# A change to a kernel

A Trainium2 kernel in raw Bass. Each change is traced through the code before it is run; then its result is given, and at the end why.

## The inputs

From the reference program:

~~~python
kernel_name = 'mk_gnn_resnorm_d4_gnn_r64_20ba9a'
~~~

The reference program's inputs, by name, type and shape:

~~~text
x: float32 [50000, 128]
src: int32 [25000]
dst: int32 [25000]
edge_attr_50: float32 [25000, 50]
edge_weight: float32 [25000]
L0_gnn_W_pre: float32 [128, 128]
L0_gnn_b_pre: float32 [128]
L0_gnn_W1: float32 [128, 128]
L0_gnn_b1: float32 [128]
L0_gnn_W2: float32 [128, 128]
L0_gnn_b2: float32 [128]
L0_gnn_gamma: float32 [128]
L0_gnn_beta: float32 [128]
L1_gnn_W: float32 [128, 128]
L1_gnn_b: float32 [128]
L1_gnn_gamma: float32 [128]
L1_gnn_beta: float32 [128]
L2_gnn_W_n2m: float32 [128, 64]
L2_gnn_W_edge: float32 [50, 64]
L2_gnn_W_q: float32 [64, 64]
L2_gnn_b_q: float32 [64]
L2_gnn_W_k: float32 [64, 64]
L2_gnn_b_k: float32 [64]
L2_gnn_W_v: float32 [64, 64]
L2_gnn_b_v: float32 [64]
L2_gnn_W_e: float32 [64, 64]
L2_gnn_W_skip: float32 [64, 64]
L2_gnn_b_skip: float32 [64]
L2_gnn_W_beta: float32 [192, 1]
L2_gnn_W_m2n: float32 [64, 128]
L3_gnn_W1: float32 [128, 128]
L3_gnn_b1: float32 [128]
L3_gnn_W2: float32 [128, 128]
L3_gnn_b2: float32 [128]
~~~

## The kernel

This version passes the check below. Parts that the changes do not touch are left out, as marked.

~~~python
from contextlib import ExitStack
import concourse.bass as bass
from concourse import mybir
from concourse.alu_op_type import AluOpType as ALU
F32, BF16, I32 = mybir.dt.float32, mybir.dt.bfloat16, mybir.dt.int32
ACT = mybir.ActivationFunctionType
P = 128
N, E, D = 50000, 25000, 128
R, M, H = 50, 64, 4
C = M // H
EPS = 1e-5
G = 8
NB = -(-N // (P * G))
NPAD = NB * P * G
COLS = NB * G
LAST = N - (NB - 1) * P * G
LASTP = LAST // G
assert LAST % G == 0 and G == 8 and NPAD > N
ET = -(-E // P)
T = 4
EB = ET // T
EPAD = ET * P
assert ET % T == 0 and EB == NB
W = T * P
EROW = 256
ER = EPAD // EROW
AHEAD = 2
FAR = float(1 << 17)
BIG = 1e30
class Batch:
    def __init__(self, i, unroll, c):
        self.i, self.unroll, self.c, self.n = i, unroll, c, i * unroll + c
    def slot(self, m):
        return self.c % m
    def turn(self, m):
        return self.i * (self.unroll // m) + self.c // m
    def is_last(self, n):
        return isinstance(self.n, int) and self.n == n - 1
def pipeline(eng, n, unroll, depth, body):
    head = unroll * (-(-(depth + 2) // unroll))
    rounds = (n - head) // unroll
    def peeled(s):
        return lambda k: Batch(0, unroll, s - k) if 0 <= s - k < n else None
    for s in range(head):
        body(peeled(s))
    with eng.Fori(0, rounds) as i:
        for u in range(unroll):
            body(lambda k, u=u: Batch(i, unroll, head + u - k))
    for s in range(head + unroll * rounds, n + depth):
        body(peeled(s))
def after(eng, sem, b, lag=0, per=1, n=None):
    value = per * (b.n + 1 - lag)
    if isinstance(value, int):
        if value <= 0:
            return
        value = value if n is None else min(value, per * n)
    eng.wait_ge(sem, value)
def landed(eng, sems, b, per):
    eng.wait_ge(sems[b.slot(len(sems))], per * (b.turn(len(sems)) + 1))
def freed(eng, sems, b, per):
    value = per * b.turn(len(sems))
    if not (isinstance(value, int) and value == 0):
        eng.wait_ge(sems[b.slot(len(sems))], value)
def all_landed(eng, sems, n, per):
    for s in range(len(sems)):
        eng.wait_ge(sems[s], per * ((n + len(sems) - 1 - s) // len(sems)))
class Steps:
    def __init__(self, eng, sem, per):
        self.eng, self.sem, self.per = eng, sem, per
    def start(self, batch):
        self.batch, self.k = batch, 0
    def made(self, instruction):
        instruction.then_inc(self.sem, 1)
        self.k += 1
        self.eng.wait_ge(self.sem, self.batch * self.per + self.k)
    def end(self):
        assert self.k == self.per, (self.k, self.per)
def pass_semaphores(nc, ctx, prefix):
    made = []
    def sem(name):
        made.append(nc.alloc_semaphore(prefix + name))
        return made[-1]
    def clear():
        nc.clear_and_free_semaphores(made)
        nc.all_engine_barrier()
    ctx.callback(clear)
    return sem
def carry(eng, sem):
    eng.sem_inc(sem, 1)
def over_tiles(row, tiles=G):
    return row.unsqueeze(1).broadcast_to([P, tiles, row.shape[-1]])
def over_width(cols, width=D):
    return cols.unsqueeze(2).broadcast_to([P, cols.shape[-1], width])
def table_rows(table, batch, width=D):
    return table[bass.ds(batch * (P * G), P * G), :].rearrange("(p k) d -> p (k d)", p=P)
def flat(tile):
    return tile.rearrange("p k d -> p (k d)")
def node_stats(dve, steps, z, stats, sums, diff):
    for t in range(G):
        last = dve.bn_stats(stats[:, t, :], z[:, t, :])
    steps.made(last)
    dve.tensor_tensor(sums, stats[:, :, 1:3], stats[:, :, 4:6], ALU.add)
    steps.made(dve.tensor_tensor(diff, stats[:, :, 1], stats[:, :, 4], ALU.subtract))
    steps.made(dve.scalar_tensor_tensor(diff, diff, 0.25, diff, ALU.mult, ALU.mult))
    return dve.scalar_tensor_tensor(sums[:, :, 1], sums[:, :, 1], 1.0 / D, diff, ALU.mult, ALU.add)
class NodeInput:
    def __init__(self, sem, n_tables, slots, reads_x=False):
        self.sems = [sem(f"loaded{i}") for i in range(slots)]
        self.per, self.reads_x = 16 * n_tables, reads_x
    def landed(self, eng, b):
        s, turn = b.slot(len(self.sems)), b.turn(len(self.sems))
        more = 16 if self.reads_x and b.is_last(NB) else 0
        eng.wait_ge(self.sems[s], self.per * (turn + 1) + more)
    def load(self, sp, tile, table, b, width=D):
        sem = self.sems[b.slot(len(self.sems))]
        if table.shape[0] == NPAD or not b.is_last(NB):
            sp.dma_start(flat(tile), table_rows(table, b.n, width)).then_inc(sem, 16)
            return
        rest = table[(NB - 1) * P * G:N, :].rearrange("(p k) d -> p (k d)", k=G)
        sp.dma_start(flat(tile[0:96]), rest[0:96]).then_inc(sem, 16)
        sp.dma_start(flat(tile[96:LASTP]), rest[96:LASTP]).then_inc(sem, 16)
def prepare(nc, k, a):
    with ExitStack() as ctx:
        sb = lambda name, shape, dt=F32: ctx.enter_context(nc.sbuf_tensor(name, shape, dt))
        ps = lambda name, shape: ctx.enter_context(nc.psum_tensor(name, shape, F32))
        sem = pass_semaphores(nc, ctx, "")
        idx_loaded, w_loaded, zero_made, ident_made = sem("idx_loaded"), sem("w_loaded"), sem("zero_made"), sem("ident_made")
        rows_made, turned, cols_made = sem("rows_made"), sem("turned"), sem("cols_made")
        keep_stored, keep_loaded, dve_steps = sem("keep_stored"), sem("keep_loaded"), sem("dve_steps")
# ... lines 130 to 133 left out
        part = sb("part", [ER, EROW], I32)
# ... lines 135 to 137 left out
        keep_r = sb("keep_r", [ER, EROW], BF16)
# ... lines 139 to 156 left out
        block = ctx.enter_context(nc.Block())
        @block.sync
        def _(sp):
            ext = a["dst_ext"]
            sp.dma_start(dst_i[:, 1:EROW + 1], ext[1:EPAD + 1].rearrange("(r c) -> r c", c=EROW)).then_inc(idx_loaded, 16)
            sp.dma_start(dst_i[:, 0:1], ext[0:EPAD].rearrange("(r c) -> r c", c=EROW)[:, 0:1],
                         allow_slow_non_contiguous=True).then_inc(idx_loaded, 16)
            sp.dma_start(dst_i[:, EROW + 1:EROW + 2], ext[2:EPAD + 2].rearrange("(r c) -> r c", c=EROW)[:, EROW - 1:EROW],
                         allow_slow_non_contiguous=True).then_inc(idx_loaded, 16)
            sp.dma_start(src_i[:], a["src"].rearrange("(r c) -> r c", c=EROW)).then_inc(idx_loaded, 16)
            sp.dma_start(rows[:, 3, :], a["edge_weight"].rearrange("(r c) -> r c", c=EROW)).then_inc(idx_loaded, 16)
            sp.wait_ge(zero_made, 1)
            for s in range(0, NB, 7):
                sp.dma_start(k["agg"][s * P * G:(s + 7) * P * G, :].rearrange("(b p k) d -> p b (k d)", p=P, k=G),
                             k["zero"][:].unsqueeze(1).broadcast_to([P, 7, G * D])).then_inc(k["agg_zeroed"], 16)
            sp.wait_ge(rows_made, 1)
            sp.dma_start(k["keep_dram"].rearrange("(r c) -> r c", c=EROW), keep_r[:]).then_inc(keep_stored, 16)
            sp.wait_ge(keep_stored, 16)
            sp.dma_start(k["keep"][:], k["keep_dram"].partition_broadcast(P)).then_inc(keep_loaded, 16)
            sp.wait_ge(keep_loaded, 16)
            for s in range(0, NB, 7):
                sp.dma_start(k["agg_m"][s * P * G:(s + 7) * P * G, :].rearrange("(b p k) d -> p b (k d)", p=P, k=G),
                             k["zero"][:, 0:G * M].unsqueeze(1).broadcast_to([P, 7, G * M])).then_inc(k["agg_m_zeroed"], 16)
        weights = [(k["w_pre"], a["L0_gnn_W_pre"]), (k["w1"], a["L0_gnn_W1"]), (k["w2"], a["L0_gnn_W2"]), (k["w_l1"], a["L1_gnn_W"]),
                   (k["w_m2n"][0:M, :], a["L2_gnn_W_m2n"]), (k["w_m2n"][M:2 * M, :], a["L2_gnn_W_m2n"]), (k["w1_l3"], a["L3_gnn_W1"]), (k["w2_l3"], a["L3_gnn_W2"]),
                   (wn2m, a["L2_gnn_W_n2m"]), (wedge, a["L2_gnn_W_edge"]), (we, a["L2_gnn_W_e"]), (wskip, a["L2_gnn_W_skip"]),
                   (wqkv[:, 0, :], a["L2_gnn_W_q"]), (wqkv[:, 1, :], a["L2_gnn_W_v"]), (wqkv[:, 2, :], a["L2_gnn_W_k"]),
                   (wbeta, a["L2_gnn_W_beta"].rearrange("(j m) o -> m (j o)", m=M))]
        columns = [(k["b_pre_c"], a["L0_gnn_b_pre"]), (k["b1_c"], a["L0_gnn_b1"]), (bskip_c, a["L2_gnn_b_skip"])]
        wide = [(k["b2_r"], a["L0_gnn_b2"]), (k["gamma0_r"], a["L0_gnn_gamma"]), (k["beta0_r"], a["L0_gnn_beta"]), (k["b_pre_r"], a["L0_gnn_b_pre"]),
                (k["b_l1_r"], a["L1_gnn_b"]), (k["gamma1_r"], a["L1_gnn_gamma"]), (k["beta1_r"], a["L1_gnn_beta"]), (k["b1_l3_r"], a["L3_gnn_b1"]), (k["b2_l3_r"], a["L3_gnn_b2"])]
        n_weights = len(weights) + len(columns) + 1 + 2
        @block.scalar
        def _(act):
            with nc.allow_non_contiguous_dma(reason="vectors of a few hundred bytes, once"):
                for tile, source in weights:
                    act.dma_start(tile if isinstance(tile, bass.AP) else tile[:], source).then_inc(w_loaded, 16)
                for tile, source in columns:
                    act.dma_start(tile[:], source.unsqueeze(1)).then_inc(w_loaded, 16)
                act.wait_ge(const_made, 1)
                act.dma_start(k["b_q"][M:2 * M, :], a["L2_gnn_b_q"].unsqueeze(1)).then_inc(w_loaded, 16)
                act.dma_start(k["w_ev"][R:R + 1, 0:M], a["L2_gnn_b_v"].unsqueeze(0)).then_inc(w_loaded, 16)
                act.dma_start(k["w_ev"][R:R + 1, M:2 * M], a["L2_gnn_b_k"].unsqueeze(0)).then_inc(w_loaded, 16)
                for tile, source in wide:
                    act.dma_start(tile[:], source.partition_broadcast(P)).then_inc(wide_loaded, 16)
            act.wait_ge(w_loaded, 16 * n_weights)
            act.wait_ge(wide_loaded, 16 * len(wide))
        @block.gpsimd
        def _(pool):
            pool.memset(k["zero"][:], 0.0).then_inc(zero_made, 1)
            pool.memset(k["ident"][:], 0.0).then_inc(pool_steps, 1)
            pool.wait_ge(pool_steps, 1)
            pool.affine_select(out=k["ident"][:], in_=k["ident"][:], compare_op=ALU.not_equal, fill=1.0, base=0,
                               pattern=[[-1, P]], channel_multiplier=1).then_inc(ident_made, 1)
            pool.iota(ind[:], pattern=[[1, COLS]], base=0, channel_multiplier=0).then_inc(ident_made, 1)
            pool.memset(k["head_sum"][:], 1.0).then_inc(pool_steps, 1)
            pool.wait_ge(pool_steps, 2)
            pool.affine_select(out=k["head_sum"][:], in_=k["head_sum"][:], compare_op=ALU.is_ge, fill=0.0, base=-M,
# ... lines 215 to 229 left out
        def bias_parts(dve, steps, out, row):
            w = row.shape[-1]
            steps.made(dve.tensor_copy(bias_hi[:, 0:w], row))
            steps.made(dve.tensor_tensor(bias_a[:, 0:w], row, bias_hi[:, 0:w], ALU.subtract))
            steps.made(dve.tensor_copy(bias_mid[:, 0:w], bias_a[:, 0:w]))
            steps.made(dve.tensor_tensor(bias_a[:, 0:w], bias_a[:, 0:w], bias_mid[:, 0:w], ALU.subtract))
            steps.made(dve.tensor_scalar(bias_b[:, 0:w], bias_hi[:, 0:w], k["ident"][:, 0:1], None, ALU.mult))
            steps.made(dve.scalar_tensor_tensor(bias_b[:, 0:w], bias_mid[:, 0:w], k["ident"][:, 1:2], bias_b[:, 0:w], ALU.mult, ALU.add))
            steps.made(dve.scalar_tensor_tensor(out, over_tiles(bias_a[:, 0:w], 4), k["ident"][:, 2:3], over_tiles(bias_b[:, 0:w], 4),
                                                ALU.mult, ALU.add))
        tables = [k["src_lo"], k["src_hi"], k["src_c"], k["weight_c"], k["dst_lo"], k["dst_hi"], k["last_c"]]
        @block.vector
        def _(dve):
# ... lines 243 to 248 left out
            dve.memset(k["ones_b"][:], 1.0)
            dve.wait_ge(idx_loaded, 16 * 5)
            for at, ids in ((0, src_i[:]), (4, dst_i[:, 1:EROW + 1])):
                steps.made(dve.tensor_scalar(part[:], ids, 3, P - 1, ALU.logical_shift_right, ALU.bitwise_and))
# ... lines 253 to 258 left out
            steps.made(dve.tensor_copy(dst_f[:], dst_i[:]))
            dve.tensor_tensor(keep_r[:], dst_f[:, 1:EROW + 1], dst_f[:, 0:EROW], ALU.is_equal).then_inc(rows_made, 1)
            steps.made(dve.tensor_tensor(rows[:, 6, :], dst_f[:, 1:EROW + 1], dst_f[:, 2:EROW + 2], ALU.is_equal))
            dve.scalar_tensor_tensor(rows[:, 6, :], rows[:, 6, :], FAR, dst_f[:, 1:EROW + 1], ALU.mult, ALU.add).then_inc(rows_made, 1)
            dve.wait_ge(ident_made, 5)
            dve.tensor_copy(k["count_iota"][:], ind[:])
# ... lines 265 to 282 left out
            dve.tensor_copy(lhs[0:M, 1, :], bskip_c[:].broadcast_to([M, P]))
            dve.tensor_copy(lhs[0:M, 2, :], wsum[:].broadcast_to([M, P])).then_inc(mul_ready, 1)
            dve.wait_ge(mul_done, 1)
            dve.tensor_copy(n2m_t[:], mm[0][0:M, 0:P])
# ... lines 287 to 304 left out
        def _(pe):
            pe.wait_ge(ident_made, 5)
            pe.wait_ge(rows_made, 2)
            sources = [rows[:, i, :] for i in range(7)] + [dst_f[:, 1:EROW + 1]]
            for n, source in enumerate(sources):
# ... lines 310 to 330 left out
def scatter_rows(pool, table, rows, indices, landed):
    for t in range(T):
        pool.indirect_dma_start(table, bass.IndirectOffsetOnAxis(indices[:, t:t + 1], 0), rows[:, t, :], None,
                                bounds_check=NPAD - 1, oob_is_err=False).then_inc(landed, 16)
def gather_rows(pool, rows, table, indices, landed):
    for t in range(T):
        pool.indirect_dma_start(rows[:, t, :], None, table,
                                bass.IndirectOffsetOnAxis(indices[:, t:t + 1], 0)).then_inc(landed, 16)
def edges_layer0(nc, k, a):
    with ExitStack() as ctx:
        sb = lambda name, shape, dt=F32: ctx.enter_context(nc.sbuf_tensor(name, shape, dt))
        ps = lambda name, shape: ctx.enter_context(nc.psum_tensor(name, shape, F32))
        sem = pass_semaphores(nc, ctx, "")
        index_ready, sindex_ready, turned, xt_ready, h_done, h_ready = map(sem, ("e0_index", "e0_sindex", "e0_turned", "e0_xt", "e0_h_done", "e0_h"))
        summed, r_done, r_ready, out_done, out_ready = map(sem, ("e0_summed", "e0_r_done", "e0_r", "e0_out_done", "e0_out"))
# ... lines 346 to 352 left out
        xt, hs, agg, r1, out = (sb(x, [P, 2, W]) for x in ("xt", "hs", "aggs", "r1", "e0_rows_out"))
# ... lines 354 to 360 left out
        DEPTH = 4
        @block.gpsimd
        def _(pool):
            pool.memset(agg[:, 1, W - 1:W], 0.0).then_inc(const, 1)
            pool.memset(zero_b[:], 0.0).then_inc(const, 1)
            def step(at):
                if b := at(1):
                    s = b.slot(2)
                    after(pool, index_ready, b)
                    after(pool, turned, b, lag=2)
                    carry(pool, issued)
                    gather_rows(pool, rows[:, s], a["x"], gi[:, s], gathered[s])
                if b := at(4):
                    s = b.slot(2)
                    after(pool, sindex_ready, b)
                    after(pool, out_ready, b)
                    pool.wait_ge(k["agg_zeroed"], 16 * (NB // 7))
                    carry(pool, issued)
                    scatter_rows(pool, k["agg"], out[:, s].rearrange("p (t d) -> p t d", t=T), si[:, s], scattered[s])
            pipeline(pool, EB, 2, DEPTH, step)
            all_landed(pool, scattered, EB, 16 * T)
        @block.tensor
        def _(pe):
            pe.wait_ge(const, 2)
            for c in range(2):
                pe.matmul(p_count[c][:, 0:COLS], zero_b[:, 0:P], zero_b[:], start=True, stop=False)
            def step(at):
                if b := at(3):
                    s = b.slot(2)
                    after(pe, summed, b)
                    after(pe, r_ready, b, lag=1)
                    pe.matmul(p_r[:], k["w1"][:], agg[:, s, :], start=True, stop=True).then_inc(r_done, 1)
                if b := at(2):
                    s = b.slot(2)
# ... lines 395 to 424 left out
        def _(act):
            def step(at):
# ... lines 427 to 431 left out
                if b := at(3):
                    s = b.slot(2)
                    after(act, r_done, b)
                    after(act, out_done, b, lag=2)
                    act.activation(r1[:, s, :], p_r[:], ACT.Relu, bias=k["b1_c"][:]).then_inc(r_ready, 1)
                if b := at(2):
                    s = b.slot(2)
                    after(act, h_done, b)
                    after(act, summed, b, lag=2)
                    act.activation(hs[:, s, :], p_h[:], ACT.Identity, bias=k["b_pre_c"][:]).then_inc(h_ready, 1)
            pipeline(act, EB, 2, DEPTH, step)
            act.wait_ge(deg_ready, 1)
            act.activation(k["dinv_src"][:], deg[:, 0, :], ACT.Sqrt)
            act.activation(k["dinv_dst"][:], deg[:, 1, :], ACT.Sqrt).then_inc(deg_root, 1)
        @block.vector
        def _(dve):
            out_steps_ = Steps(dve, out_steps, 1)
            dve.wait_ge(const, 1)
            def step(at):
                if b := at(0):
                    s = b.slot(2)
                    freed(dve, gathered, b, 16 * T)
                    dve.tensor_copy(gi[:, s, :], k["gather_i"][:, bass.ds(b.n * T, T)]).then_inc(index_ready, 1)
                if b := at(3):
                    s = b.slot(2)
                    freed(dve, scattered, b, 16 * T)
                    dve.tensor_copy(si[:, s, :], k["scatter_i"][:, bass.ds(b.n * T, T)]).then_inc(sindex_ready, 1)
                if b := at(2):
                    s = b.slot(2)
# ... lines 461 to 463 left out
                    dve.tensor_tensor_scan(agg[:, s, :], k["keep"][:, bass.ds(b.n * W, W)], hs[:, s, :],
                                           agg[:, 1 - s, W - 1:W], ALU.mult, ALU.add).then_inc(summed, 1)
                if b := at(3):
                    s = b.slot(2)
# ... lines 468 to 472 left out
                    dve.scalar_tensor_tensor(tiles(out[:, s, :]), tiles(out[:, s, :]), 0.0, over_tiles(k["none0_r"][:], T),
                                             ALU.max, ALU.subtract).then_inc(out_ready, 1)
                if b := at(0):
                    s = b.slot(2)
# ... lines 477 to 487 left out
            dve.reciprocal(k["dinv_src"][:], k["dinv_src"][:]).then_inc(degree_steps, 1)
            dve.reciprocal(k["dinv_dst"][:], k["dinv_dst"][:]).then_inc(degree_steps, 1)
            dve.wait_ge(degree_steps, 2)
            dve.tensor_tensor(k["sum_w"][:], k["dinv_src"][:], k["valid"][:], ALU.mult).then_inc(degree_steps, 1)
            dve.wait_ge(degree_steps, 3)
            dve.tensor_tensor(k["square_w"][:], k["sum_w"][:], k["sum_w"][:], ALU.mult)
def edges_sum(nc, k, name, source, weighted, with_residual=False):
    with ExitStack() as ctx:
        sb = lambda n, shape, dt=F32: ctx.enter_context(nc.sbuf_tensor(name + n, shape, dt))
        ps = lambda n, shape: ctx.enter_context(nc.psum_tensor(name + n, shape, F32))
        sem = pass_semaphores(nc, ctx, name)
        index_ready, sindex_ready, scaled, turned, summed, back, out_ready, const = map(
            sem, ("index", "sindex", "scaled", "turned", "summed", "back", "out_ready", "const"))
# ... lines 501 to 505 left out
        agg, out = sb("sums", [P, 2, W]), sb("out", [P, 2, W])
# ... lines 507 to 513 left out
        DEPTH = 4
        @block.sync
        def _(sp):
            def step(at):
                if b := at(0):
                    s = b.slot(2)
                    freed(sp, part_stored, b, 16)
                    nodes.load(sp, x[:, s], k["x3"], b)
                    nodes.load(sp, part[:, s], source, b)
                if b := at(1):
                    after(sp, part_ready, b)
                    sp.dma_start(table_rows(k["part"], b.n), flat(part[:, b.slot(2)])).then_inc(part_stored[b.slot(2)], 16)
            if with_residual:
                pipeline(sp, NB, 2, DEPTH, step)
                all_landed(sp, part_stored, NB, 16)
        @block.gpsimd
        def _(pool):
            pool.memset(agg[:, 1, W - 1:W], 0.0).then_inc(const, 1)
            def step(at):
                if b := at(1):
# ... lines 534 to 568 left out
        def _(act):
            def step(at):
                if b := at(3):
                    s = b.slot(2)
                    after(act, back, b)
                    freed(act, scattered, b, 16 * T)
                    act.activation(out[:, s, :], p_o[s][:], ACT.Copy).then_inc(out_ready, 1)
            pipeline(act, EB, 2, DEPTH, step)
        @block.vector
        def _(dve):
            dve.wait_ge(const, 1)
            def step(at):
                if b := at(0):
                    s = b.slot(2)
                    freed(dve, gathered, b, 16 * T)
                    dve.tensor_copy(gi[:, s, :], k["gather_i"][:, bass.ds(b.n * T, T)]).then_inc(index_ready, 1)
                if b := at(3):
                    s = b.slot(2)
                    freed(dve, scattered, b, 16 * T)
                    dve.tensor_copy(si[:, s, :], k["scatter_i"][:, bass.ds(b.n * T, T)]).then_inc(sindex_ready, 1)
                if b := at(2):
                    s = b.slot(2)
# ... lines 591 to 597 left out
                    dve.tensor_tensor_scan(agg[:, s, :], k["keep"][:, bass.ds(b.n * W, W)], p_t[s][:],
                                           agg[:, 1 - s, W - 1:W], ALU.mult, ALU.add).then_inc(summed, 1)
                if b := with_residual and at(1):
                    s = b.slot(2)
                    nodes.landed(dve, b)
                    for t in range(G):
                        last = dve.scalar_tensor_tensor(part[:, s, t, :], part[:, s, t, :], k["dinv_dst"][:, bass.ds(b.n * G + t, 1)], x[:, s, t, :],
                                                        ALU.mult, ALU.add)
                    last.then_inc(scaled_part, 1)
                    after(dve, scaled_part, b)
                    dve.tensor_tensor(part[:, s], part[:, s], over_tiles(k["b2_l3_r"][:]), ALU.add).then_inc(part_ready, 1)
            pipeline(dve, EB, 2, DEPTH, step)
def edges_attention(nc, k, a):
    with ExitStack() as ctx:
        sb = lambda n, shape, dt=F32: ctx.enter_context(nc.sbuf_tensor("at_" + n, shape, dt))
        ps = lambda n, shape: ctx.enter_context(nc.psum_tensor("at_" + n, shape, F32))
# ... lines 614 to 619 left out
        U = 4
# ... lines 621 to 640 left out
        DEPTH = 6
        @block.sync
        def _(sp):
            sp.wait_ge(const, 1)
            def step(at):
                if b := at(1):
                    s = b.slot(2)
                    after(sp, vk_done, b, lag=U)
                    sp.dma_start(attr[0:R, b.slot(U), :], a["edge_attr_t"][:, bass.ds(b.n * W, W)]).then_inc(attr_loaded[b.slot(U)], 16)
            pipeline(sp, EB, U, DEPTH, step)
        @block.gpsimd
# ... lines 652 to 765 left out
                    highest.made(dve.tensor_scalar(restart[:], k["keep"][0:H, bass.ds(b.n * W, W)], 1.0, BIG, ALU.subtract, ALU.mult))
# ... lines 767 to 793 left out
def nodes_layer0(nc, k, a):
    with ExitStack() as ctx:
        sb = lambda n, shape, dt=F32: ctx.enter_context(nc.sbuf_tensor("n0_" + n, shape, dt))
        ps = lambda n, shape: ctx.enter_context(nc.psum_tensor("n0_" + n, shape, F32))
# ... lines 798 to 802 left out
        U = 6
        source = NodeInput(sem, 2, U, reads_x=True)
        x1_stored, hs_stored = ([sem(f"{n}{i}") for i in range(2)] for n in ("x1_stored", "hs_stored"))
        x, agg, z = (sb(n, [P, U, G, D]) for n in ("x", "agg", "z"))
# ... lines 807 to 814 left out
        DEPTH = 7
# ... lines 816 to 835 left out
            def step(at):
                if b := at(3):
                    u = b.slot(U)
                    after(pool, norm1, b)
                    pool.tensor_tensor(z[:, u], z[:, u], over_tiles(k["gamma0_r"][:]), ALU.mult).then_inc(gamma_done, 1)
                    after(pool, beta_done, b)
                    after(pool, gamma_done, b)
                    pool.tensor_tensor(z[:, u], z[:, u], x[:, u], ALU.add).then_inc(res_ready, 1)
                if b := at(2):
                    u = b.slot(U)
                    after(pool, x_turned, b)
                    pool.tensor_tensor(x[:, u], x[:, u], over_tiles(k["beta0_r"][:]), ALU.add).then_inc(beta_done, 1)
# ... lines 848 to 959 left out
def nodes_batch_stats(nc, k, a):
    with ExitStack() as ctx:
        sb = lambda n, shape, dt=F32: ctx.enter_context(nc.sbuf_tensor("bs_" + n, shape, dt))
        ps = lambda n, shape: ctx.enter_context(nc.psum_tensor("bs_" + n, shape, F32))
        sem = pass_semaphores(nc, ctx, "bs_")
        sum_ready, out_ready, square_ready, used, const, totals, steps_, root = map(
            sem, ("sum", "out", "square", "used", "const", "totals", "steps", "root"))
        U = 4
        source = NodeInput(sem, 2, U)
        h, agg, sq = sb("h", [P, U, G, D]), sb("agg", [P, U, G, D]), sb("sq", [P, 2, G, D])
        ones, zero = sb("ones", [P, P]), sb("zero", [P, 512])
        mean, var = sb("mean", [P, D]), sb("var", [P, D])
        p_sum, p_sq = ps("p_sum", [P, 4, D]), ps("p_sq", [P, 4, D])
        block = ctx.enter_context(nc.Block())
        DEPTH = 2
        @block.sync
        def _(sp):
            def step(at):
                if b := at(0):
                    u = b.slot(U)
                    after(sp, used, b, lag=U)
                    source.load(sp, h[:, u], k["hs1"], b)
                    source.load(sp, agg[:, u], k["agg"], b)
            pipeline(sp, NB, U, DEPTH, step)
        @block.gpsimd
        def _(pool):
            pool.memset(ones[:], 1.0)
            pool.memset(zero[:], 0.0).then_inc(const, 1)
# ... lines 988 to 992 left out
            def step(at):
                if b := at(2):
                    after(pe, out_ready, b)
                    for c in range(2):
                        pe.matmul(p_sum[:], ones[:], h[:, b.slot(U), 4 * c:4 * c + 4, :], start=False, stop=False, skip_group_check=True)
                    after(pe, square_ready, b)
                    for c in range(2):
                        last = pe.matmul(p_sq[:], ones[:], sq[:, b.slot(2), 4 * c:4 * c + 4, :], start=False, stop=False, skip_group_check=True)
                    last.then_inc(used, 1)
# ... lines 1002 to 1006 left out
        def _(act):
            def step(at):
                if b := at(1):
                    after(act, out_ready, b)
                    after(act, used, b, lag=2)
                    act.activation(sq[:, b.slot(2)], h[:, b.slot(U)], ACT.Square).then_inc(square_ready, 1)
            pipeline(act, NB, U, DEPTH, step)
            act.wait_ge(steps_, 6)
            act.activation(var[:], var[:], ACT.Sqrt, bias=k["eps"][:]).then_inc(root, 1)
        @block.vector
        def _(dve):
            def step(at):
                if b := at(0):
                    u = b.slot(U)
                    source.landed(dve, b)
                    dve.tensor_tensor(h[:, u], h[:, u], agg[:, u], ALU.add).then_inc(sum_ready, 1)
                if b := at(0):
                    u = b.slot(U)
                    after(dve, sum_ready, b)
                    dve.tensor_tensor(h[:, u], h[:, u], over_width(k["sum_w"][:, bass.ds(b.n * G, G)]), ALU.mult).then_inc(out_ready, 1)
# ... lines 1027 to 1043 left out
def nodes_layer1(nc, k, a):
    with ExitStack() as ctx:
        sb = lambda n, shape, dt=F32: ctx.enter_context(nc.sbuf_tensor("n1_" + n, shape, dt))
        sem = pass_semaphores(nc, ctx, "n1_")
        sum_ready, scaled, shifted, z_ready, var, root, scale_ready, x2_ready, steps_, norm_steps = map(
            sem, ("sum", "scaled", "shifted", "z", "var", "root", "scale", "x2", "steps", "norm_steps"))
        U = 6
        source = NodeInput(sem, 3, U)
        x2_stored = [sem(f"x2_stored{i}") for i in range(2)]
        x, h, agg = (sb(n, [P, U, G, D]) for n in ("x", "h", "agg"))
        z, x2 = sb("z", [P, 2, G, D]), sb("x2", [P, 2, G, D])
        diff = sb("diff", [P, G])
        stats, mv, r, nm = sb("stats", [P, G, 6]), sb("mv", [P, 2, G, 2]), sb("r", [P, 2, G]), sb("nm", [P, 2, G])
        block = ctx.enter_context(nc.Block())
        DEPTH = 3
        @block.sync
        def _(sp):
            def step(at):
                if b := at(0):
                    u = b.slot(U)
                    after(sp, z_ready, b, lag=U)
                    source.load(sp, x[:, u], k["x1"], b)
                    source.load(sp, h[:, u], k["hs1"], b)
                    source.load(sp, agg[:, u], k["agg"], b)
                if b := at(3 + AHEAD):
                    after(sp, x2_ready, b)
                    sp.dma_start(table_rows(k["x2"], b.n), flat(x2[:, b.slot(2)])).then_inc(x2_stored[b.slot(2)], 16)
# ... lines 1071 to 1073 left out
        def _(pool):
            def step(at):
                if b := at(0):
                    u = b.slot(U)
                    source.landed(pool, b)
                    pool.tensor_tensor(h[:, u], h[:, u], agg[:, u], ALU.add).then_inc(sum_ready, 1)
                if b := at(1):
                    u = b.slot(U)
                    after(pool, scaled, b)
                    pool.tensor_tensor(h[:, u], h[:, u], over_tiles(k["bn_shift_r"][:]), ALU.add).then_inc(shifted, 1)
            pipeline(pool, NB, U, DEPTH, step)
        @block.scalar
        def _(act):
            def step(at):
                if b := at(3):
                    s = b.slot(2)
                    after(act, var, b)
                    act.activation(r[:, s], mv[:, s, :, 1], ACT.Sqrt, bias=k["eps"][:]).then_inc(root, 1)
                    after(act, scale_ready, b)
                    freed(act, x2_stored, b, 16)
                    for t in range(G):
                        last = act.activation(x2[:, s, t, :], z[:, s, t, :], ACT.Identity, scale=r[:, s, t:t + 1], bias=nm[:, s, t:t + 1])
                    last.then_inc(x2_ready, 1)
            pipeline(act, NB, U, DEPTH, step)
        @block.vector
        def _(dve):
            steps, norm = Steps(dve, steps_, 3), Steps(dve, norm_steps, 1)
            def step(at):
# ... lines 1102 to 1108 left out
                if b := at(3):
# ... lines 1110 to 1113 left out
                    norm.end()
                    dve.scalar_tensor_tensor(nm[:, s], mv[:, s, :, 0], -0.5, r[:, s], ALU.mult, ALU.mult).then_inc(scale_ready, 1)
                if b := at(2):
                    s, u = b.slot(2), b.slot(U)
# ... lines 1118 to 1121 left out
                    steps.start(b.n)
                    node_stats(dve, steps, z[:, s], stats, mv[:, s], diff[:]).then_inc(var, 1)
                    steps.end()
            pipeline(dve, NB, U, DEPTH, step)
def nodes_layer2(nc, k, a):
    with ExitStack() as ctx:
        sb = lambda n, shape, dt=F32: ctx.enter_context(nc.sbuf_tensor("n2_" + n, shape, dt))
        ps = lambda n, shape: ctx.enter_context(nc.psum_tensor("n2_" + n, shape, F32))
# ... lines 1130 to 1132 left out
        mix_turned, mixt_ready, m_done, z_ready, var, root, scale_ready, x3_ready = map(
            sem, ("mix_turned", "mixt", "m_done", "z", "var", "root", "scale", "x3"))
        x3_turned, x3t_ready, y_done, hs_ready, gate_steps, mix_steps, steps_, pool_steps = map(
            sem, ("x3_turned", "x3t", "y_done", "hs", "gate_steps", "mix_steps", "steps", "pool_steps"))
        U = 6
# ... lines 1138 to 1144 left out
        diff = sb("diff", [P, G])
        stats, mv, r, nm = sb("stats", [P, G, 6]), sb("mv", [P, 2, G, 2]), sb("r", [P, 2, G]), sb("nm", [P, 2, G])
# ... lines 1147 to 1151 left out
        DEPTH = 6
        @block.sync
        def _(sp):
            def step(at):
                if b := at(0):
                    u = b.slot(U)
                    after(sp, z_ready, b, lag=U)
                    source.load(sp, x[:, u], k["x2"], b)
                    source.load(sp, msg[:, u], k["agg_m"], b, M)
                if b := at(6 + AHEAD):
                    after(sp, hs_ready, b)
                    sp.dma_start(table_rows(k["hs3"], b.n), flat(hs[:, b.slot(2)])).then_inc(hs_stored[b.slot(2)], 16)
                if b := at(4 + AHEAD):
                    after(sp, x3_ready, b)
                    sp.dma_start(table_rows(k["x3"], b.n), flat(x3[:, b.slot(2)])).then_inc(x3_stored[b.slot(2)], 16)
            pipeline(sp, NB, U, DEPTH + AHEAD, step)
            all_landed(sp, x3_stored, NB, 16)
            all_landed(sp, hs_stored, NB, 16)
        @block.gpsimd
        def _(pool):
            pool.memset(half[:], -0.5).then_inc(pool_steps, 1)
            pool.wait_ge(pool_steps, 1)
            def step(at):
                if b := at(4):
                    s = b.slot(2)
                    after(pool, var, b)
                    carry(pool, issued)
                    pool.tensor_scalar(r[:, s], mv[:, s, :, 1], EPS, None, ALU.add).then_inc(pool_steps, 1)
                    pool.wait_ge(pool_steps, b.n + 2)
                    pool.tensor_tensor(r[:, s], r[:, s], half[:], ALU.pow).then_inc(root, 1)
# ... lines 1182 to 1271 left out
        def _(dve):
            gates, mixes, steps = Steps(dve, gate_steps, 1), Steps(dve, mix_steps, 1), Steps(dve, steps_, 3)
            def step(at):
# ... lines 1275 to 1283 left out
                if b := at(4):
                    s = b.slot(2)
                    after(dve, root, b)
                    dve.scalar_tensor_tensor(nm[:, s], mv[:, s, :, 0], -0.5, r[:, s], ALU.mult, ALU.mult).then_inc(scale_ready, 1)
                if b := at(3):
                    s, u = b.slot(2), b.slot(U)
# ... lines 1290 to 1294 left out
                    steps.start(b.n)
                    node_stats(dve, steps, z[:, s], stats, mv[:, s], diff[:]).then_inc(var, 1)
                    steps.end()
                if b := at(1):
# ... lines 1299 to 1306 left out
                if b := at(6):
                    after(dve, y_done, b)
                    freed(dve, hs_stored, b, 16)
                    dve.tensor_tensor(hs[:, b.slot(2)], p_y[:], over_width(k["dinv_dst"][:, bass.ds(b.n * G, G)]), ALU.mult).then_inc(hs_ready, 1)
            pipeline(dve, NB, U, DEPTH, step)
def nodes_layer3_middle(nc, k, a):
    with ExitStack() as ctx:
        sb = lambda n, shape, dt=F32: ctx.enter_context(nc.sbuf_tensor("n3_" + n, shape, dt))
        ps = lambda n, shape: ctx.enter_context(nc.psum_tensor("n3_" + n, shape, F32))
        sem = pass_semaphores(nc, ctx, "n3_")
        sum_ready, scaled, g_ready, turned, gt_ready, y_done, y_ready = map(sem, ("sum", "scaled", "g", "turned", "gt", "y_done", "y"))
        U = 4
        source = NodeInput(sem, 2, U)
        stored = [sem(f"stored{i}") for i in range(2)]
        h, agg = sb("h", [P, U, G, D]), sb("agg", [P, U, G, D])
# ... lines 1322 to 1324 left out
        DEPTH = 3
        @block.sync
        def _(sp):
            def step(at):
                if b := at(0):
                    u = b.slot(U)
                    after(sp, turned, b, lag=U)
                    source.load(sp, h[:, u], k["hs3"], b)
                    source.load(sp, agg[:, u], k["agg"], b)
                if b := at(3 + AHEAD):
                    after(sp, y_ready, b)
                    sp.dma_start(table_rows(k["hs4"], b.n), flat(y[:, b.slot(2)])).then_inc(stored[b.slot(2)], 16)
            pipeline(sp, NB, U, DEPTH + AHEAD, step)
            all_landed(sp, stored, NB, 16)
        @block.gpsimd
        def _(pool):
            def step(at):
                if b := at(0):
                    u = b.slot(U)
                    source.landed(pool, b)
                    pool.tensor_tensor(h[:, u], h[:, u], agg[:, u], ALU.add).then_inc(sum_ready, 1)
            pipeline(pool, NB, U, DEPTH, step)
        @block.tensor
# ... lines 1348 to 1366 left out
            def step(at):
                if b := at(3):
                    s = b.slot(2)
                    after(act, y_done, b)
                    freed(act, stored, b, 16)
                    act.activation(y[:, s], p_y[s][:], ACT.Copy).then_inc(y_ready, 1)
                if b := at(2):
                    s = b.slot(2)
                    after(act, turned, b)
                    after(act, y_done, b, lag=2)
                    act.activation(gt[:, s], p_t[s][:], ACT.Copy).then_inc(gt_ready, 1)
            pipeline(act, NB, U, DEPTH, step)
        @block.vector
        def _(dve):
            def step(at):
                if b := at(1):
                    u = b.slot(U)
                    after(dve, sum_ready, b)
                    for t in range(G):
                        last = dve.scalar_tensor_tensor(h[:, u, t, :], h[:, u, t, :], k["dinv_dst"][:, bass.ds(b.n * G + t, 1)], k["b1_l3_r"][:],
                                                        ALU.mult, ALU.add)
                    last.then_inc(scaled, 1)
                    after(dve, scaled, b)
                    dve.scalar_tensor_tensor(h[:, u], h[:, u], 0.0, over_width(k["dinv_dst"][:, bass.ds(b.n * G, G)]), ALU.max, ALU.mult).then_inc(g_ready, 1)
            pipeline(dve, NB, U, DEPTH, step)
def nodes_layer3_out(nc, k, a):
    with ExitStack() as ctx:
        sb = lambda n, shape, dt=F32: ctx.enter_context(nc.sbuf_tensor("n4_" + n, shape, dt))
        sem = pass_semaphores(nc, ctx, "n4_")
        z_ready, var, root, scale_ready, out_ready, steps_, norm_steps = map(
            sem, ("z", "var", "root", "scale", "out", "steps", "norm_steps"))
        U = 6
        source = NodeInput(sem, 2, U)
        stored = [sem(f"stored{i}") for i in range(2)]
        part, agg = sb("part", [P, U, G, D]), sb("agg", [P, U, G, D])
        z, out = sb("z", [P, 2, G, D]), sb("out", [P, 2, G, D])
        diff = sb("diff", [P, G])
        stats, mv, r, nm = sb("stats", [P, G, 6]), sb("mv", [P, 2, G, 2]), sb("r", [P, 2, G]), sb("nm", [P, 2, G])
        block = ctx.enter_context(nc.Block())
        DEPTH = 1
        @block.sync
        def _(sp):
            def step(at):
                if b := at(0):
                    u = b.slot(U)
                    after(sp, z_ready, b, lag=U)
                    source.load(sp, part[:, u], k["part"], b)
                    source.load(sp, agg[:, u], k["agg"], b)
                if b := at(1 + AHEAD):
# ... lines 1416 to 1421 left out
                    else:
                        sp.dma_start(table_rows(a["out"], b.n), flat(out[:, s])).then_inc(stored[s], 16)
            pipeline(sp, NB, U, DEPTH + AHEAD, step)
            for s in range(2):
                sp.wait_ge(stored[s], 16 * ((NB + 1 - s) // 2 + ((NB - 1) % 2 == s)))
        @block.scalar
        def _(act):
            def step(at):
                if b := at(1):
                    s = b.slot(2)
                    after(act, var, b)
                    act.activation(r[:, s], mv[:, s, :, 1], ACT.Sqrt, bias=k["eps"][:]).then_inc(root, 1)
                    after(act, scale_ready, b)
                    freed(act, stored, b, 16)
                    for t in range(G):
                        last = act.activation(out[:, s, t, :], z[:, s, t, :], ACT.Identity, scale=r[:, s, t:t + 1], bias=nm[:, s, t:t + 1])
                    last.then_inc(out_ready, 1)
            pipeline(act, NB, U, DEPTH, step)
        @block.vector
        def _(dve):
            steps, norm = Steps(dve, steps_, 3), Steps(dve, norm_steps, 1)
            def step(at):
                if b := at(0):
                    s, u = b.slot(2), b.slot(U)
                    source.landed(dve, b)
                    after(dve, out_ready, b, lag=2)
                    for t in range(G):
                        last = dve.scalar_tensor_tensor(z[:, s, t, :], agg[:, u, t, :], k["dinv_dst"][:, bass.ds(b.n * G + t, 1)], part[:, u, t, :],
                                                        ALU.mult, ALU.add)
                    last.then_inc(z_ready, 1)
                if b := at(1):
                    s = b.slot(2)
                    norm.start(b.n)
                    after(dve, root, b)
                    norm.made(dve.reciprocal(r[:, s], r[:, s]))
                    norm.end()
                    dve.scalar_tensor_tensor(nm[:, s], mv[:, s, :, 0], -0.5, r[:, s], ALU.mult, ALU.mult).then_inc(scale_ready, 1)
                if b := at(0):
                    s = b.slot(2)
                    after(dve, z_ready, b)
                    steps.start(b.n)
                    node_stats(dve, steps, z[:, s], stats, mv[:, s], diff[:]).then_inc(var, 1)
                    steps.end()
            pipeline(dve, NB, U, DEPTH, step)
def build(nc, a, passes=99):
    with ExitStack() as ctx:
        made = {}
        for name, shape, dt in (
                ("ident", [P, P], F32), ("zero", [P, G * D], F32), ("eps", [P, 1], F32), ("keep", [P, EPAD], BF16), ("count_iota", [P, COLS], F32),
                ("valid", [P, COLS], F32), ("dinv_src", [P, COLS], F32), ("dinv_dst", [P, COLS], F32),
                ("sum_w", [P, COLS], F32), ("square_w", [P, COLS], F32),
                ("src_lo", [P, ET], F32), ("src_hi", [P, ET], F32), ("src_c", [P, ET], F32), ("weight_c", [P, ET], F32),
                ("dst_lo", [P, ET], F32), ("dst_hi", [P, ET], F32), ("last_c", [P, ET], F32), ("dst_c", [P, ET], F32),
                ("gather_i", [P, ET], I32), ("scatter_i", [P, ET], I32), ("dst_i", [P, ET], I32),
                ("w_pre", [P, D], F32), ("w1", [P, D], F32), ("w2", [P, D], F32), ("w_l1", [P, D], F32),
                ("w_m2n", [P, D], F32), ("w1_l3", [P, D], F32), ("w2_l3", [P, D], F32),
                ("w_q", [P, 2 * M], F32), ("w_vk", [P, 2 * M], F32), ("w_ev", [R + 1, 2 * M], F32), ("w_r", [P, M + 1], F32),
                ("b_q", [P, 1], F32), ("b_r", [P, M + 1], F32), ("w_out", [P, M], F32),
                ("head_sum", [P, H], F32), ("head_spread", [H, M], F32),
                ("b_pre_c", [P, 1], F32), ("b1_c", [P, 1], F32), ("gamma1_r", [P, D], F32), ("beta1_r", [P, D], F32),
                ("b2_r", [P, D], F32), ("none0_r", [P, D], F32), ("gamma0_r", [P, D], F32), ("beta0_r", [P, D], F32),
                ("b_pre_r", [P, D], F32), ("b_l1_r", [P, D], F32), ("b1_l3_r", [P, D], F32), ("b2_l3_r", [P, D], F32),
                ("ones_b", [P, P], BF16), ("bias_h", [P, 4, D], BF16), ("bias_l1", [P, 4, D], BF16), ("bias_r", [P, 4, M + 1], BF16),
                ("bn_scale_r", [P, D], F32), ("bn_shift_r", [P, D], F32)):
            made[name] = ctx.enter_context(nc.sbuf_tensor("k_" + name, shape, dt))
        for name, width in (("agg", D), ("agg_m", M), ("x1", D), ("hs1", D), ("x2", D), ("x3", D), ("hs3", D), ("hs4", D), ("part", D)):
            made[name] = nc.dram_tensor("t_" + name, [NPAD, width], F32).ap()
        k = made
        k["keep_dram"] = nc.dram_tensor("t_keep", [EPAD], BF16).ap()
        k["agg_zeroed"] = ctx.enter_context(nc.semaphore("agg_zeroed"))
        k["agg_m_zeroed"] = ctx.enter_context(nc.semaphore("agg_m_zeroed"))
        todo = [
            lambda: prepare(nc, k, a),
            lambda: edges_layer0(nc, k, a),
            lambda: nodes_layer0(nc, k, a),
            lambda: edges_sum(nc, k, "e1_", k["hs1"], True),
            lambda: nodes_batch_stats(nc, k, a),
            lambda: nodes_layer1(nc, k, a),
            lambda: edges_attention(nc, k, a),
            lambda: nodes_layer2(nc, k, a),
            lambda: edges_sum(nc, k, "e3_", k["hs3"], False),
            lambda: nodes_layer3_middle(nc, k, a),
            lambda: edges_sum(nc, k, "e4_", k["hs4"], False, with_residual=True),
            lambda: nodes_layer3_out(nc, k, a),
        ]
        for run in todo[:passes]:
            run()
        if passes < 7:
            with nc.Block() as blk:
                @blk.sync
                def _(sp):
                    sp.wait_ge(k["agg_m_zeroed"], 112)
def kernel(**inputs):
# ... lines 1515 to 1529 left out
    a = {n: nc.dram_tensor("in_" + n, v.shape, mybir.dt.from_np(v.dtype), kind="ExternalInput").ap()
                           for n, v in arrays.items()}
    a["out"] = nc.dram_tensor("out", (N, D), F32, kind="ExternalOutput").ap()
# ... lines 1533 to 1536 left out
~~~

## The check

Each version is built for the chip and then run in the instruction-level simulator with its race detector on. The run must end, and the outputs must be finite and agree with the reference within bounds. A version can fail by a data race, a semaphore race, a deadlock, NaN or inf, wrong values, a read of memory that it has not written, or a refusal by the build. The simulator fills memory that was never written with NaN and refuses most reads of bytes that still belong to an earlier tile. The race detector takes semaphore waits and drains, with what follows from them, as order. Queue order serves between TensorE's matmuls and transposes, except in the row-tile case below; on another engine it does not order a compute instruction's write after an earlier compute instruction's read, whatever the distance. It also counts as data races, when nothing orders them, two engines on one PSUM bank and 32-partition quadrant, reads included; two matmuls from different row tiles of one tiling mode into one bank and quadrant; and two Pool instructions in which different Q7 cores both read or both write the same 16 partitions, the cores being counted from each operand's start partition. A wait on an engine's compute instruction covers its earlier compute instructions. Most reads of SBUF or PSUM bytes last written under another tensor's name are refused, padding included.

## Change 1, to the kernel above

~~~diff
--- before.py
+++ after.py
@@ -166,14 +166,11 @@
             sp.dma_start(src_i[:], a["src"].rearrange("(r c) -> r c", c=EROW)).then_inc(idx_loaded, 16)
             sp.dma_start(rows[:, 3, :], a["edge_weight"].rearrange("(r c) -> r c", c=EROW)).then_inc(idx_loaded, 16)
             sp.wait_ge(zero_made, 1)
-            for s in range(0, NB, 7):
-                sp.dma_start(k["agg"][s * P * G:(s + 7) * P * G, :].rearrange("(b p k) d -> p b (k d)", p=P, k=G),
-                             k["zero"][:].unsqueeze(1).broadcast_to([P, 7, G * D])).then_inc(k["agg_zeroed"], 16)
-            sp.wait_ge(rows_made, 1)
-            sp.dma_start(k["keep_dram"].rearrange("(r c) -> r c", c=EROW), keep_r[:]).then_inc(keep_stored, 16)
-            sp.wait_ge(keep_stored, 16)
-            sp.dma_start(k["keep"][:], k["keep_dram"].partition_broadcast(P)).then_inc(keep_loaded, 16)
-            sp.wait_ge(keep_loaded, 16)
+            for b in range(NB):
+                if b >= 2:
+                    sp.wait_ge(k["agg_zeroed"], 16 * (b - 1))
+                sp.dma_start(table_rows(k["agg"], b), k["zero"][:]).then_inc(k["agg_zeroed"], 16)
+            sp.wait_ge(idx_loaded, 16 * 5)
             for s in range(0, NB, 7):
                 sp.dma_start(k["agg_m"][s * P * G:(s + 7) * P * G, :].rearrange("(b p k) d -> p b (k d)", p=P, k=G),
                              k["zero"][:, 0:G * M].unsqueeze(1).broadcast_to([P, 7, G * M])).then_inc(k["agg_m_zeroed"], 16)
@@ -199,6 +196,11 @@
                 act.dma_start(k["w_ev"][R:R + 1, M:2 * M], a["L2_gnn_b_k"].unsqueeze(0)).then_inc(w_loaded, 16)
                 for tile, source in wide:
                     act.dma_start(tile[:], source.partition_broadcast(P)).then_inc(wide_loaded, 16)
+            act.wait_ge(rows_made, 1)
+            act.dma_start(k["keep_dram"].rearrange("(r c) -> r c", c=EROW), keep_r[:]).then_inc(keep_stored, 16)
+            act.wait_ge(keep_stored, 16)
+            act.dma_start(k["keep"][:], k["keep_dram"].partition_broadcast(P)).then_inc(keep_loaded, 16)
+            act.wait_ge(keep_loaded, 16)
             act.wait_ge(w_loaded, 16 * n_weights)
             act.wait_ge(wide_loaded, 16 * len(wide))
         @block.gpsimd
@@ -374,7 +376,7 @@
                     s = b.slot(2)
                     after(pool, sindex_ready, b)
                     after(pool, out_ready, b)
-                    pool.wait_ge(k["agg_zeroed"], 16 * (NB // 7))
+                    pool.wait_ge(k["agg_zeroed"], 16 * NB)
                     carry(pool, issued)
                     scatter_rows(pool, k["agg"], out[:, s].rearrange("p (t d) -> p t d", t=T), si[:, s], scattered[s])
             pipeline(pool, EB, 2, DEPTH, step)
@@ -1399,7 +1401,7 @@
         source = NodeInput(sem, 2, U)
         stored = [sem(f"stored{i}") for i in range(2)]
         part, agg = sb("part", [P, U, G, D]), sb("agg", [P, U, G, D])
-        z, out = sb("z", [P, 2, G, D]), sb("out", [P, 2, G, D])
+        z, out = sb("z", [P, 3, G, D]), sb("out", [P, 2, G, D])
         diff = sb("diff", [P, G])
         stats, mv, r, nm = sb("stats", [P, G, 6]), sb("mv", [P, 2, G, 2]), sb("r", [P, 2, G]), sb("nm", [P, 2, G])
         block = ctx.enter_context(nc.Block())
@@ -1434,7 +1436,7 @@
                     after(act, scale_ready, b)
                     freed(act, stored, b, 16)
                     for t in range(G):
-                        last = act.activation(out[:, s, t, :], z[:, s, t, :], ACT.Identity, scale=r[:, s, t:t + 1], bias=nm[:, s, t:t + 1])
+                        last = act.activation(out[:, s, t, :], z[:, b.slot(3), t, :], ACT.Identity, scale=r[:, s, t:t + 1], bias=nm[:, s, t:t + 1])
                     last.then_inc(out_ready, 1)
             pipeline(act, NB, U, DEPTH, step)
         @block.vector
@@ -1444,9 +1446,9 @@
                 if b := at(0):
                     s, u = b.slot(2), b.slot(U)
                     source.landed(dve, b)
-                    after(dve, out_ready, b, lag=2)
-                    for t in range(G):
-                        last = dve.scalar_tensor_tensor(z[:, s, t, :], agg[:, u, t, :], k["dinv_dst"][:, bass.ds(b.n * G + t, 1)], part[:, u, t, :],
+                    after(dve, out_ready, b, lag=3)
+                    for t in range(G):
+                        last = dve.scalar_tensor_tensor(z[:, b.slot(3), t, :], agg[:, u, t, :], k["dinv_dst"][:, bass.ds(b.n * G + t, 1)], part[:, u, t, :],
                                                         ALU.mult, ALU.add)
                     last.then_inc(z_ready, 1)
                 if b := at(1):
@@ -1460,7 +1462,7 @@
                     s = b.slot(2)
                     after(dve, z_ready, b)
                     steps.start(b.n)
-                    node_stats(dve, steps, z[:, s], stats, mv[:, s], diff[:]).then_inc(var, 1)
+                    node_stats(dve, steps, z[:, b.slot(3)], stats, mv[:, s], diff[:]).then_inc(var, 1)
                     steps.end()
             pipeline(dve, NB, U, DEPTH, step)
 def build(nc, a, passes=99):
~~~

### Trace

1. Hunks in order.
 - `prepare`, sync: seven wide zeroing DMAs of `agg` become one per batch on `agg_zeroed`, with a running wait; the store and reload of `keep` leave this queue; a wait on `idx_loaded` at 80 is added.
 - `prepare`, scalar: the `keep_r` to `keep_dram` to `keep` chain arrives, on `rows_made`, `keep_stored` and `keep_loaded`.
 - `edges_layer0`, Pool: the wait on `agg_zeroed` goes from `16 * (NB // 7)` to `16 * NB`.
 - `nodes_layer3_out`: `z` grows from 2 to 3 slots; the Identity read, the z write, its `out_ready` lag and the `node_stats` read change to `b.slot(3)` and lag 3. `mv`, `r`, `nm` and `out` stay at 2 slots.

2. Coverage of the zeroing. NB = ceil(50000 / 1024) = 49. `table_rows(k["agg"], b)` covers rows 1024b to 1024b + 1023, viewed as 128 partitions of 8 × 128 = 1024 elements. `k["zero"]` is [P, G * D] = [128, 1024]. Batches 0 to 48 cover rows 0 to 50175, which is NPAD = 50176. The source is written by Pool's memset, and `sp.wait_ge(zero_made, 1)` stands before the loop. Shapes and bytes agree.

3. Waits inside that loop, by hand:
 - b = 0: no wait, DMA 0 adds 16 when it finishes.
 - b = 1: no wait, DMA 1 adds 16 to the same semaphore.
 - b = 2: `sp.wait_ge(k["agg_zeroed"], 16 * (b - 1))` asks for 16.
 When that wait is evaluated, DMA 0 and DMA 1 are both issued and nothing orders them. Can 16 be met by anything except DMA 0's full count? The Trainium skill on DMA says a DMA's increment is made of up to sixteen contributions from engines finishing independently, that completion is not FIFO per issuing engine, and that two DMAs in flight sharing one semaphore let the later one's early contributions fill the earlier one's count. So the value 16 can be DMA 0 alone, DMA 1 alone, or a mixture. The wait can be met by different increments.

4. A middle trip and the last. At b = 25 the wait is for 384, while DMAs 0 to 24 can add 400; the last 16 may be missing from any DMA not yet proved complete. At b = 48 the wait is for 752 with 768 issued. Every trip from b = 2 leaves one DMA's worth of slack, so each of the 47 waits is ambiguous. Does any other line separate the two DMAs? The semaphore is a single `k["agg_zeroed"]`, not a pair indexed by parity, and no drain or other wait stands inside the loop. Nothing closes the question.

5. Does the ambiguity damage data? The wait guards no reuse: `zero` is only read and the destination rows are disjoint. Pool's later wait for 16 * 49 = 784 equals the total of all increments, so it is exact and the scatter follows the full zeroing. Values would be right. The race detector, however, judges waits and increments, and a partial count over unordered DMAs is a semaphore race by itself. The printed full-count waits, such as `idx_loaded` at 16 * 5 with exactly five DMAs, differ from this: there every increment is needed.

6. The `keep` chain on scalar. `rows_made` first rises after DVE's write of `keep_r`; DVE waits for `idx_loaded` at 80, whose five DMAs are issued by sync before the loop. The second increment of `rows_made` comes from the same engine later, so `>= 1` means the `keep_r` write. `keep_stored` at 16 precedes the reload, and `keep_loaded` at 16 precedes the end of the block. Each has a single DMA on its semaphore. The weight DMAs are issued before the new wait, so a DVE consumer of them is not held by it. The new `idx_loaded` wait on sync is again a full count. No cycle appears in the printed lines; lines 243 to 248 are left out.

7. `z` with three slots. The unroll is 6, divisible by 3, so slot(3) is consistent between peeled and looped trips. Batches 0, 1, 2 write slots 0, 1, 2 unguarded; batch 3 writes slot 0 after `out_ready` reaches 1, which is Identity of batch 0. Batch 48 uses slot 0 after `out_ready` reaches 46, covering batch 45. DVE's own bn_stats reads of the old slot are covered by the `steps` waits.

8. The two-slot `mv`, `r` and `nm` lost the lag-2 wait. Could Sqrt of batch b overwrite `r[:, s]` before Identity of b - 2 has read it, both on ScalarE? Sqrt b waits `var` b. In DVE's trip b the order is z b, then `after(dve, root, b)` for b - 1, then stats b. `root` of b - 1 comes from Sqrt b - 1, queued after Identity b - 2, and a wait on an engine's compute instruction covers its earlier compute instructions. So `r` is ordered, and `nm` b likewise through `root` b. `mv[:, s]` of b is written after `root` b - 1, which covers Sqrt b - 2; DVE's own earlier `nm` read is covered by its wait on `z_ready` b. All closed.

9. Space: `z` grows by 4096 bytes per partition in a pass with 24 KiB each for `part` and `agg`; growth is small. The activation operands keep their [128, 128] shapes.

10. Weighing. The z ring and the moved `keep` chain hold. The loop of step 3 places a partial-count wait on a semaphore shared by two DMAs in flight, on every schedule and in the first pass. The forecast is a semaphore race at the wait for b = 2, on `agg_zeroed`, before any value could be compared.

Verdict before the run: it fails with a semaphore race (chance of passing: 7 in 100).

### Result

The version failed with a semaphore race.

~~~text
SemaphoreRace: SP (I-61) waits for semaphore $100 agg_zeroed >= 16, which can be met by SP (I-58) (incremented it to 16) and also by SP (I-59) (incremented it to 32): on hardware the wait may pass after either.
~~~

## Trying a fix

Step 3 found this fault: at b = 2 `16 * (b - 1)` asks `agg_zeroed` for 16, and unordered DMAs b = 0 (I-58) and b = 1 (I-59) can each meet it. The repair must count everything issued: waiting for `16 * b` on even b does so and still allows two in flight.

~~~diff
--- before.py
+++ after.py
@@ -168,6 +168,6 @@
             sp.wait_ge(zero_made, 1)
             for b in range(NB):
-                if b >= 2:
-                    sp.wait_ge(k["agg_zeroed"], 16 * (b - 1))
+                if b >= 2 and b % 2 == 0:
+                    sp.wait_ge(k["agg_zeroed"], 16 * b)
                 sp.dma_start(table_rows(k["agg"], b), k["zero"][:]).then_inc(k["agg_zeroed"], 16)
             sp.wait_ge(idx_loaded, 16 * 5)
~~~

Before batch b exactly b zeroing DMAs have been issued, so each even wait needs all their increments, up to 768 at b = 48; later increments follow the wait. The total stays 784 for Pool, so no deadlock arises. No buffer or semaphore is added. The remaining risk is a fault hidden so far in the `keep` chain or the `z` ring, whose two-slot `r` depends on `root` covering the earlier Identity; both appear ordered. Chance of passing: 90 in 100.

The patched version passed the check.

The run confirms that waiting for `16 * b` on even b, all that has been issued, closes the race; the patched version was not run on a chip. The patch cures the fault and keeps two DMAs in flight. It gives up the overlap between pairs, since both DMAs of a pair must finish before the next is issued. Counting everything issued on one semaphore is not the only repair: with one semaphore for even and one for odd batches, a wait for `16 * (b // 2)` on that of batch b would also need every increment issued on it, with Pool waiting for both totals. The `z` ring and the moved `keep` chain passed along with it, neither tested alone.

## Why change 1 failed

The Trainium skill's page on DMA gives the rule that decides the case: completion is not FIFO per issuing engine, and two DMAs in flight on one semaphore can fill each other's count.

The former code issued its seven DMAs with no partial wait, and Pool waited for all 112.

Only the checker objects: the running wait guards no reuse, and Pool's wait for `16 * NB` needs every increment.

The trace in hindsight. The forecast was right. Steps 3 and 4 decided it: they set each awaited count against what had been issued, over 47 waits, and all recount correctly. Step 5 rightly separated harmless data from an ambiguous wait. The result settles that the checker rejects such a wait even where it protects no bytes. The patched version keeps the three-slot `z` ring and the moved `keep` chain and passes, so steps 6 to 8 are supported there. Step 6 said that lines 243 to 248 are left out.

To carry over. When a loop of DMAs gains a throttling wait on a shared completion semaphore, compare the awaited count with everything already issued on it: if it is less than the full total, another DMA's increments can meet the wait, even where no data depends on it, unless the increments left out are ordered after those that the wait counts.
